# A change to a kernel

A Trainium2 kernel in raw Bass. Each change is traced through the code before it is run; then its result is given, and at the end why.

## The inputs

From the reference program:

~~~python
kernel_name = 'mk_gnn_ffn_d1_gnn_r32_0c6442'
~~~

The reference program's inputs, by name, type and shape:

~~~text
x: float32 [3125, 256]
src: int32 [53125]
dst: int32 [53125]
L0_gnn_W: float32 [256, 256]
L0_gnn_att_src: float32 [4, 64]
L0_gnn_att_dst: float32 [4, 64]
L0_gnn_bias: float32 [256]
L0_ffn_W_fx: float32 [256, 512]
L0_ffn_b_fx: float32 [512]
L0_ffn_W_x: float32 [256, 512]
L0_ffn_b_x: float32 [512]
L0_ffn_W_slice: float32 [64, 64]
L0_ffn_b_slice: float32 [64]
L0_ffn_W_q: float32 [64, 64]
L0_ffn_W_k: float32 [64, 64]
L0_ffn_W_v: float32 [64, 64]
L0_ffn_W_out: float32 [512, 256]
L0_ffn_b_out: float32 [256]
L0_ffn_temperature: float32 [1, 8, 1, 1]
~~~

## The kernel

This version passes the check below. Parts that the changes do not touch are left out, as marked.

~~~python
from contextlib import ExitStack
import concourse.bass as bass
from concourse import mybir
F32 = mybir.dt.float32
BF16 = mybir.dt.bfloat16
I32 = mybir.dt.int32
ALU = mybir.AluOpType
ACT = mybir.ActivationFunctionType
X = mybir.AxisListType.X
XY = mybir.AxisListType.XY
P = 128
ROW = 512
CPG = 8
GE = CPG * P
# ... lines 15 to 19 left out
    def add(self, ins):
        ins.then_inc(self.sem, 1)
        self.k += 1
    def wait(self):
        self.eng.wait_ge(self.sem, self.base + self.k)
# ... lines 25 to 27 left out
    def add(self, ins):
        ins.then_inc(self.sem, 1)
        self.k += 1
        return ins
    def wait(self):
        self.eng.wait_ge(self.sem, self.base + self.k)
def build(nc, x, src, dst, W, att_src, att_dst, gbias, W_fx, b_fx, W_x, b_x, W_slice, b_slice,
          W_q, W_k, W_v, W_out, b_out, temperature, out):
    N, D = x.shape
    E = src.shape[0]
    H, C = att_src.shape
# ... lines 39 to 41 left out
    NT = -(-N // P)
    LAST = N - (NT - 1) * P
    NG = -(-E // GE)
    NG += NG % 2
    ROWS = NG * GE // ROW
# ... lines 47 to 49 left out
    AW = D + 2 * H
    RPG = GE // ROW
    NB = 4
# ... lines 53 to 58 left out
    with ctx:
# ... lines 60 to 63 left out
        bank = [ctx.enter_context(nc.psum_tensor(f"bank{i}", [P, 512], F32)) for i in range(8)]
# ... lines 65 to 87 left out
        es, ed, esf, edf, emi, emf, Wx, WxT, attb, watt, uv, uu, su, ab, abr = (prep[k] for k in prep)
# ... lines 89 to 97 left out
        ident = sb("ident", [P, P])
# ... lines 99 to 103 left out
        Wg = sb("Wg", [P, 2, D + 2 * H])
# ... lines 105 to 119 left out
        idx = sb("idx", [P, ROWS * 4], I32)
        idxg = sb("idxg", [P, NB, CPG], I32)
        slot = sb("slot", [P, ROWS * 4], BF16)
        gmm = sb("gmm", [1, 2, NG])
        gi = sb("gi", [1, NG], I32)
        gblk = sb("gblk", [1, NG], I32)
        gmi = sb("gmi", [1, NG], I32)
        gmf = sb("gmf", [1, NG])
        mhi = sb("mhi", [P, NG])
        mlo = sb("mlo", [P, NG])
# ... lines 130 to 136 left out
        xn = sb("xn", [P, 2, D])
        xT = sb("xT", [P, 2, D])
        acc = sb("acc", [P, NT + 1, AW])
# ... lines 140 to 147 left out
        oh = sb("oh", [P, 2, CPG, P])
        tsa = sb("tsa", [P, 2, 2 * H * 3], BF16)
        tsl = sb("tsl", [P, 2, 2 * H * 3], BF16)
        abe = sb("abe", [P, 2, CPG, 2 * H])
        ee = sb("ee", [P, 2, CPG, 2 * H])
        we = sb("we", [P, 2, CPG, 2 * H])
# ... lines 154 to 168 left out
        idx_of = lambda k: idx[:, bass.ds(k, 1)]
# ... lines 170 to 184 left out
        thr_i = sb("thr_i", [1, NG + 2], I32)
        thr = sb("thr", [1, NG + 2])
        s_w = sem("s_w"); s_w2 = sem("s_w2"); s_es = sem("s_es"); s_ed = sem("s_ed")
# ... lines 188 to 190 left out
        s_gm = sem("s_gm"); s_gmT = sem("s_gmT"); s_idx = sem("s_idx"); s_flag = sem("s_flag")
        s_wxT = sem("s_wxT"); s_wxTc = sem("s_wxTc"); s_wl = sem("s_wl"); s_wlc = sem("s_wlc")
        s_var = sem("s_var"); s_sd = sem("s_sd"); s_xn = sem("s_xn"); s_xnT = sem("s_xnT"); s_xTc = sem("s_xTc")
        s_xp = sem("s_xp"); s_xpc = sem("s_xpc"); s_tab = sem("s_tab"); s_r2 = sem("s_r2"); s_r2T = sem("s_r2T")
        s_dg = sem("s_dg"); s_G = sem("s_G"); s_ea = sem("s_ea"); s_ex = sem("s_ex"); s_edge = sem("s_edge")
        s_gat = [sem(f"s_gat{i}") for i in range(NB)]
        s_db = [sem(f"s_db{i}") for i in range(2)]
        s_ot = sem("s_ot"); s_ts = sem("s_ts"); s_oh = sem("s_oh"); s_lk = sem("s_lk"); s_ab = sem("s_ab")
        s_sc = sem("s_sc"); s_ee = sem("s_ee"); s_wg = sem("s_wg"); s_sca = sem("s_sca"); s_mm = sem("s_mm"); s_mg = sem("s_mg")
        x_dst = sem("x_dst"); x_go = sem("x_go"); x_ix = sem("x_ix"); x_gat = [sem(f"x_gat{u}") for u in range(CPG)]; x_got = sem("x_got"); x_db = sem("x_db")
# ... lines 201 to 206 left out
        s_lg = sem("s_lg"); s_exl = sem("s_exl"); s_sw = sem("s_sw"); s_tok = sem("s_tok")
        s_swT = sem("s_swT"); s_swc = sem("s_swc")
        s_f = sem("s_f"); s_fp = sem("s_fp"); s_fa = sem("s_fa")
        s_cp = sem("s_cp"); s_y = sem("s_y"); s_yo = sem("s_yo")
# ... lines 211 to 231 stand in the diff
            return a.rearrange("p (h g) -> p h g", g=G)
        def over_slices(a):
            return a.unsqueeze(2).broadcast_to((a.shape[0], FH, G))
        def abs3(blk):
            return ab3[:, bass.ds(blk, 1), :, :].rearrange("p t e c -> p (t e c)")
        block = ctx.enter_context(nc.Block())
        @block.sync
        def _(sp):
            for i in range(XL - 1):
                a, b = i * XB, min((i + 1) * XB, NT - 1)
# ... lines 242 to 244 left out
            sp.dma_start(xs[0:LAST, NT - 1, :], x[(NT - 1) * P:N, :]).then_inc(s_x[XL - 1], 16)
# ... lines 246 to 256 left out
            def put(t):
                sp.wait_ge(s_xpc, t + 1)
                sp.dma_start(table[bass.ds(t * P, P), :], acc[:, bass.ds(t, 1), 0:TW]).then_inc(s_tab, 16)
            with sp.Fori(0, EDGE_AT) as t:
# ... lines 261 to 263 left out
            with sp.Fori(EDGE_AT, NT) as t:
                put(t)
            def spread_slots(g, b):
                if not isinstance(g, int) or g >= 2:
                    sp.wait_ge(s_ot, g - 1)
                sp.dma_start(db[:, b, :], slots_d.rearrange("(g r) c -> g (r c)", r=RPG)[bass.ds(g, 1), :]
# ... lines 270 to 273 left out
            with sp.If(general == 0):
                for g in range(NB):
                    spread_slots(g, g % 2)
                with sp.Fori(1, NG // NB) as i:
                    for u in range(NB):
                        spread_slots(NB * i + u, u % 2)
            with sp.Else():
                sp.dma_start(dst_d.rearrange("(r i) c -> r (i c)", i=4), edf[:, :]).then_inc(x_dst, 16)
                sp.wait_ge(x_dst, 16)
                with sp.Fori(0, 2 * NT) as n:
                    with sp.Fori(0, NCH) as k:
                        sp.wait_ge(x_go, n * NCH + k + 1)
                        sp.dma_start(xdst, dst_d[bass.ds(k, 1), :].broadcast_to((P, P))).then_inc(x_db, 16)
            def store(t, b, n):
                sp.wait_ge(s_yo, t + 1)
                sp.dma_start(out[bass.ds(t * P, n), :], y[0:n, b, :]).then_inc(s_st[b], 16)
            with sp.Fori(0, NT // 2) as i:
                for u in range(2):
                    store(2 * i + u, u, P)
            store(NT - 1, 0, LAST)
# ... lines 294 to 296 left out
        def _(pool):
            pool.memset(xs[:, NT - 1, :], 0.0).then_inc(s_pool, 1)
            pool.memset(ident[:, :], 0.0).then_inc(s_pool, 1)
            pool.iota(lane_i[:, :], pattern=[[0, 1]], base=0, channel_multiplier=1).then_inc(s_pool, 1)
            pool.iota(cols_i[:, :], pattern=[[1, P]], base=0, channel_multiplier=0).then_inc(s_pool, 1)
            pool.iota(thr_i[:, :], pattern=[[P, NG // 2 + 1], [0, 2]], base=P * (1 - TPI * TL), channel_multiplier=0).then_inc(s_thr, 1)
            pool.wait_ge(s_pool, 4)
            pool.wait_ge(s_thr, 1)
            pool.affine_select(out=ident[:, :], in_=ident[:, :], compare_op=ALU.not_equal, fill=1.0, base=0,
# ... lines 306 to 310 left out
            pool.memset(acc[:, NT, :], 0.0).then_inc(s_const, 1)
# ... lines 312 to 314 left out
            def gather(g, b):
                if not isinstance(g, int) or g >= NB:
                    pool.wait_ge(s_mm, g - NB + 1)
                pool.wait_ge(s_ix, g + 1)
                pool.sem_inc(s_turn, 1)
                for c in range(CPG):
                    pool.indirect_dma_start(
                        gt[:, b, c, :], None, table,
                        bass.IndirectOffsetOnAxis(idxg[:, b, c:c + 1], 0)).then_inc(s_gat[b], 16)
            pool.wait_ge(s_flag, 1)
            general = pool.value_load(flag[0:1, 0:1], min_val=0, max_val=1)
            with pool.If(general == 0):
                for g in range(NB):
                    gather(g, g)
                with pool.Fori(1, NG // NB) as i:
                    for u in range(NB):
                        gather(NB * i + u, u)
            with pool.Else():
                with pool.Fori(0, 2 * NT) as n:
                    with pool.Fori(0, NG) as m:
                        for u in range(CPG):
                            pool.wait_ge(x_ix, n * NCH + CPG * m + u + 1)
                            pool.sem_inc(x_turn, 1)
                            pool.indirect_dma_start(xrow, None, table, bass.IndirectOffsetOnAxis(idxg[:, 0, 0:1], 0)).then_inc(x_gat[u], 16)
                            pool.wait_ge(x_gat[u], 16 * (n * NG + m + 1))
                            pool.sem_inc(x_got, 1)
        @block.scalar
        def _(act):
            act.dma_start(Wg[:, :, 0:D], W.rearrange("(k p) n -> p k n", p=P)).then_inc(s_w, 16)
            for i, a in enumerate((att_src, att_dst)):
                act.dma_start(attb[:, i, :], a.rearrange("(a h) c -> a (h c)", a=1).broadcast_to((P, D))).then_inc(s_w, 16)
# ... lines 346 to 350 left out
            act.dma_start(gb[:, :], gbias.rearrange("(a n) -> a n", a=1).broadcast_to((P, D))).then_inc(s_wb, 16)
            act.dma_start(bo[:, :], b_out.rearrange("(a n) -> a n", a=1).broadcast_to((P, D))).then_inc(s_wb, 16)
            def deviation(i):
                act.wait_ge(s_var, i + 1)
# ... lines 355 to 369 stand in the diff
            for k in range(2):
                act.wait_ge(s_wxT, k + 1)
                act.copy(WxT[:, :, k * P:(k + 1) * P], bank[k][:, :].rearrange("p (j n) -> p j n", j=4)).then_inc(s_wxTc, 1)
            def half_a(t):
                act.wait_ge(s_rd, t + 1)
                for h in range(H):
                    last = act.activation(ELU[:, h * C:(h + 1) * C], flat(acc[:, bass.ds(t, 1), h * C:(h + 1) * C]), ACT.Copy, scale=rden[:, h:h + 1])
                last.then_inc(s_zz, 1)
            def elu(t):
                act.wait_ge(s_z, t + 1)
                act.activation(zr[:, :], z[:, :], ACT.Relu, scale=-1.0).then_inc(s_r, 1)
                act.wait_ge(s_r, t + 1)
                act.activation(ELU[:, 0:D], zr[:, :], ACT.Exp, scale=-1.0).then_inc(s_e, 1)
            def root(t, n):
                act.wait_ge(s_var2, t + 1)
                act.activation(sdf[:, 0:n], mvf[:, 0:n, 1], ACT.Sqrt).then_inc(s_sd2, 1)
# ... lines 386 to 398 stand in the diff
                                          accum_out=flat(nrt[:, bass.ds(t, 1), j:j + 1]))
                last.then_inc(s_swc, 1)
            def pick(g, u):
                act.copy(idxg[:, u, :], idx[:, bass.ds(g * CPG, CPG)]).then_inc(s_ix, 1)
            def rates(i, u):
                g, b = NB * i + u, u % 2
                if not (isinstance(i, int) and g < 2):
                    act.wait_ge(s_we, g - 1)
                act.wait_ge(s_gat[u], 16 * CPG * (i + 1))
                act.activation(ee[:, b, :, 0:H], gt[:, u, :, D:D + H], ACT.Exp, bias=nG[:, 0:1])
                act.activation(ee[:, b, :, H:2 * H], gt[:, u, :, D:D + H], ACT.Exp, bias=nG[:, 1:2], scale=0.2).then_inc(s_ee, 1)
            def scale(i, u):
                g = NB * i + u
                act.wait_ge(s_wg, g + 1)
                for c in range(CPG - ACH, CPG):
                    for h in range(H):
                        r = gt[:, u, c, h * C:(h + 1) * C]
                        last = act.activation(r, r, ACT.Copy, scale=gt[:, u, c, D + h:D + h + 1])
                last.then_inc(s_sca, 1)
            def iteration(i):
                for u in range(NB):
                    t = TPI * (i - TL) + u // 2
                    rates(i, u)
                    if not isinstance(i, int) or i < NI - 1:
                        pick(NB * (i + 1) + u, u)
                    if u % 2 == 0:
                        if runs(t):
                            half_a(t)
                        scale(i, u)
                        if runs(t - 3):
                            close(t - 3)
                        if runs(t):
                            elu(t)
                    else:
                        if runs(t - 2):
                            turn(t - 2)
                        scale(i, u)
                        if runs(t - 2):
# ... lines 437 to 469 stand in the diff
                    act.copy(idxg[:, 0, 0:1], idx_of(k)).then_inc(x_ix, 1)
                with act.Fori(0, NT) as j:
                    with act.Fori(0, NCH) as k:
# ... lines 473 to 475 left out
                    with act.Fori(0, NCH) as k:
# ... lines 477 to 479 left out
                def tiles(t, n, rows=P):
                    for k in range(n):
                        half_a(t + k)
                        elu(t + k)
                    root(t + n - 1, n)
                    for k in range(n):
                        turn(t + k)
                        exps(t + k)
                        close(t + k, rows)
                tiles(0, 2)
                with act.Fori(1, NT // 2) as i:
                    tiles(2 * i, 2)
                tiles(NT - 1, 1, LAST)
            for k in range(2):
                act.wait_ge(s_fp, 2 + k)
                act.copy(tokT[:, k, :], bank[4 + k][:, :]).then_inc(s_fa, 1)
            act.wait_ge(s_fp, 5)
            act.copy(qkv[:, 0, :], bank[1][0:G, :]).then_inc(s_fa, 1)
            act.wait_ge(s_f, 4)
            act.activation(at_e[:, :], at_s[:, :], ACT.Exp, scale=float(G) ** -0.5).then_inc(s_fa, 1)
            for k in range(2):
                act.wait_ge(s_fp, 9)
                act.copy(Z[:, 2 * k:2 * k + 2, :], bank[5 + k][:, :].rearrange("p (j n) -> p j n", j=2)).then_inc(s_fa, 1)
            def ffn2(t, b, n=P):
                if not isinstance(t, int) or t >= 2:
                    act.wait_ge(s_y, t - 1)
                act.copy(swb[:, b, :, 0:n], swT[:, :, bass.ds(t * P, n)]).then_inc(s_cp, 1)
            for t in range(2):
                ffn2(t, t)
            with act.Fori(1, NT // 2) as i:
                for u in range(2):
                    ffn2(2 * i + u, u)
            ffn2(NT - 1, 0, LAST)
# ... lines 513 to 525 stand in the diff
                for k in range(2):
# ... lines 527 to 537 stand in the diff
                nc.tensor.transpose(bank[0][:, i * ROWS:(i + 1) * ROWS], esf[:, i * P:(i + 1) * P], ident[0:ROWS, 0:ROWS])
                last = nc.tensor.transpose(bank[1][:, i * ROWS:(i + 1) * ROWS], emf[:, i * P:(i + 1) * P], ident[0:ROWS, 0:ROWS])
            last.then_inc(s_eT, 1)
            for i in range(2):
                last = nc.tensor.transpose(bank[2][0:1, i * ROWS:(i + 1) * ROWS], mm[:, i:i + 1], ident[0:ROWS, 0:ROWS])
# ... lines 543 to 548 stand in the diff
            mm_(bank[3][:, 0:NG], ones[0:1, :], gmf[:, :], start=True, stop=True).then_inc(s_gmT, 1)
            pe.wait_ge(s_r2, 1)
            nc.tensor.transpose(bank[5][0:2, 0:P], r2[:, :], ident[:, :]).then_inc(s_r2T, 1)
            pe.wait_ge(s_dg, 1)
# ... lines 553 to 555 left out
            for k in range(2):
                for j in range(4):
                    last = nc.tensor.transpose(bank[k][:, j * P:(j + 1) * P], Wx[:, k, j * P:(j + 1) * P], ident[:, :])
# ... lines 559 to 570 left out
            def lookup(i, u):
                g, b = NB * i + u, u % 2
                pe.wait_ge(s_ot, g + 1)
                pe.wait_ge(s_ts, g + 1)
                if not (isinstance(i, int) and g == 0):
                    pe.wait_ge(s_ab, g)
                for c in range(CPG):
                    last = mm_(LOOK[:, c * 24:(c + 1) * 24], ot[:, b, c * P:(c + 1) * P], tsl[:, b, :], start=True, stop=True)
                last.then_inc(s_lk, 1)
            def sums(i, u):
                g, b = NB * i + u, u % 2
                pe.wait_ge(s_oh, g + 1)
                pe.wait_ge(s_sc, g + 1)
                pe.wait_ge(s_sca, g + 1)
                if not (isinstance(i, int) and g == 0):
                    pe.wait_ge(s_mg, g)
# ... lines 587 to 595 stand in the diff
                last.then_inc(s_n2T, 1)
                mm_(LOGIT[:, :], onesb[:, :], blb[:, :], start=True, stop=False)
                pe.wait_ge(s_n2c, t + 1)
# ... lines 599 to 606 stand in the diff
                for j in range(4):
                    last = mm_(TOK[j], sw[0:n, j * P:(j + 1) * P], xn[0:n, b, :], start=(isinstance(t, int) and t == 0 and j % 2 == 0),
                               stop=(isinstance(t, int) and t == NT - 1), skip_group_check=True)
                last.then_inc(s_tok, 1)
            def iteration(i):
                for u in range(NB):
                    if not (isinstance(i, int) and i == NI - 1 and u == NB - 1):
                        lookup(i + (u + 1) // NB, (u + 1) % NB)
                    t = TPI * (i - TL) + u // 2
                    if u % 2 == 0 and runs(t - 3):
                        close(t - 3, (u // 2 + 1) % 2)
                    if u % 2 == 1 and runs(t - 2):
                        half_b(t - 2, u // 2)
# ... lines 620 to 622 left out
            with pe.If(general == 0):
                lookup(0, 0)
                for i in range(TL + 2):
                    iteration(i)
# ... lines 627 to 636 stand in the diff
                        pe.wait_ge(x_diag, NCH * j + k + 1)
                        mm_(bank[0][:, 0:H * P], ones[:, :], xdiag, start=True, stop=True).then_inc(x_bc, 1)
                    pe.wait_ge(x_self, j + 1)
                    pe.sem_inc(x_turn_p, 1)
                    with pe.Fori(0, NCH) as k:
                        pe.wait_ge(x_hot, NCH * j + k + 1)
                        mm_(bank[1][:, 0:2 * H], xhot, xtbl[:, :], start=True, stop=True)
                        nc.tensor.transpose(bank[2][:, 0:P], xhot, ident[:, :]).then_inc(x_lk, 1)
                        pe.wait_ge(x_rows, NCH * j + k + 1)
                        mm_(bank[3][:, 0:D + H], xhotT, xrow[:, 0:D + H], start=True, stop=True).then_inc(x_sum, 1)
                def tile(t, b, n=P):
                    half_b(t, b)
                    close(t, b, n)
                for t in range(2):
                    tile(t, t)
                with pe.Fori(1, NT // 2) as i:
                    for u in range(2):
                        tile(2 * i + u, u)
                tile(NT - 1, 0, LAST)
            pe.wait_ge(s_f, 1)
            pe.wait_ge(s_swc, NT)
            for j in range(4):
                last = nc.tensor.transpose(bank[7][0:1, j * P:(j + 1) * P], tokn[:, j, D:D + 1], ident[:, :])
            last.then_inc(s_fp, 1)
            for k in range(2):
                for j in range(4):
                    last = nc.tensor.transpose(bank[4 + k][:, j * P:(j + 1) * P], tokn[:, j, k * P:(k + 1) * P], ident[:, :])
# ... lines 664 to 668 left out
            for h in range(FH):
                s = slice(h * G, (h + 1) * G)
# ... lines 671 to 677 left out
            for h in range(FH):
                s = slice(h * G, (h + 1) * G)
# ... lines 680 to 683 left out
            for h in range(FH):
                s = slice(h * G, (h + 1) * G)
# ... lines 686 to 688 left out
            for h in range(FH):
                s = slice(h * G, (h + 1) * G)
                last = nc.tensor.transpose(bank[1][0:G, s], at_s[:, s], ident[0:G, 0:G])
# ... lines 692 to 694 left out
            for h in range(FH):
                s = slice(h * G, (h + 1) * G)
# ... lines 697 to 705 left out
            def ffn2(t, b, n=P):
                pe.wait_ge(s_cp, t + 1)
                if not isinstance(t, int) or t >= 2:
# ... lines 709 to 715 left out
            with pe.Fori(1, NT // 2) as i:
                for u in range(2):
                    ffn2(2 * i + u, u)
            ffn2(NT - 1, 0, LAST)
        @block.vector
        def _(v):
# ... lines 722 to 735 stand in the diff
                for t in tiles:
                    own.add(v.bn_stats(st[:, t, :], xs[:, t, :]))
                own.wait()
                for t in tiles:
                    own.add(v.bn_aggr(mv[:, t, :], st[:, t, :]))
                own.wait()
                v.tensor_scalar(mv[:, tiles_of(i), 1], mv[:, tiles_of(i), 1], EPS, None, ALU.add).then_inc(s_var, 1)
            def inverse(i):
                v.wait_ge(s_sd, i + 1)
                own.add(v.reciprocal(rstd[:, tiles_of(i)], rstd[:, tiles_of(i)]))
                own.wait()
            def norm(t, b):
# ... lines 748 to 756 stand in the diff
                own.add(v.tensor_copy(edf[:, :], ed[:, :]))
                v.wait_ge(s_es, 32)
                v.tensor_copy(esf[:, :], es[:, :]).then_inc(s_ef, 1)
                own.wait()
                v.tensor_copy(emf[:, :], emi[:, :]).then_inc(s_ef, 1)
                v.tensor_copy(emb[:, :], emi[:, :]).then_inc(s_ef, 1)
                v.tensor_reduce(mm[:, 0:1], edf[:, :], X, ALU.min).then_inc(s_ef, 1)
                v.tensor_reduce(mm[:, 1:2], edf[:, :], X, ALU.max).then_inc(s_ef, 1)
            def edge_chunks():
# ... lines 766 to 769 left out
                own.add(v.tensor_copy(idx[:, :].rearrange("p (q i) -> p q i", i=4), bank[0][:, 0:4 * ROWS].rearrange("p (i q) -> p q i", i=4)))
                own.add(v.tensor_copy(slot[:, :].rearrange("p (q i) -> p q i", i=4), bank[1][:, 0:4 * ROWS].rearrange("p (i q) -> p q i", i=4)))
                v.wait_ge(s_eT, 2)
                own.add(v.tensor_reduce(gmm[:, 0, :], bank[2][0:1, 0:ROWS].rearrange("p (g r) -> p g r", r=RPG), X, ALU.min))
                own.add(v.tensor_reduce(gmm[:, 1, :], bank[2][0:1, ROWS:2 * ROWS].rearrange("p (g r) -> p g r", r=RPG), X, ALU.max))
                own.wait()
                own.add(v.tensor_copy(gi[:, :], gmm[:, 0, :]))
                own.add(v.tensor_tensor(gmf[:, :], thr[:, 1:NG + 1], gmm[:, 0, :], ALU.subtract))
                own.add(v.tensor_tensor(gmm[:, 1, :], gmm[:, 1, :], gmm[:, 0, :], ALU.subtract))
                own.wait()
                own.add(v.tensor_reduce(flagf[:, 0:1], gmm[:, 1, :], X, ALU.max))
                own.add(v.tensor_reduce(flagf[:, 3:4], gmf[:, :], X, ALU.max))
                own.add(v.tensor_scalar(gblk[:, :], gi[:, :], 7, None, ALU.arith_shift_right))
                own.add(v.tensor_scalar(gmi[:, :], gi[:, :], P - 1, None, ALU.bitwise_and))
                own.wait()
                v.tensor_copy(gmf[:, :], gmi[:, :]).then_inc(s_gm, 1)
                v.sem_inc(s_idx, 1)
            moments(0)
# ... lines 788 to 805 stand in the diff
            own.add(v.tensor_reduce(r2[:, 0:1], a_src, XY, ALU.max))
            v.tensor_reduce(r2[:, 1:2], a_src, XY, ALU.min, negate=True).then_inc(s_r2, 1)
            own.wait()
            own.add(v.tensor_tensor(su[:, :, :], a_src, a_dst, ALU.add))
            own.wait()
            v.wait_ge(s_r2T, 1)
            own.add(v.tensor_reduce(g2[:, :], bank[5][0:2, 0:P], X, ALU.max))
            own.wait()
            v.tensor_scalar(dg2[:, :], ident[0:2, 0:2], g2[:, :], None, ALU.mult).then_inc(s_dg, 1)
            v.wait_ge(s_G, 1)
            own.add(v.tensor_copy(Gb[:, :], bank[6][:, 0:2]))
            own.add(v.scalar_tensor_tensor(su[:, :, :], su[:, :, :], 0.2, su[:, :, :], ALU.mult, ALU.max))
            own.wait()
            own.add(v.tensor_scalar(nG[:, 0:1], Gb[:, 0:1], -1.0, None, ALU.mult))
            own.add(v.tensor_scalar(nG[:, 1:2], Gb[:, 0:1], -0.2, None, ALU.mult))
# ... lines 821 to 830 left out
            own.add(v.scalar_tensor_tensor(uu[:, :, :], uu[:, :, :], 0.2, uu[:, :, :], ALU.mult, ALU.max))
            own.wait()
            own.add(v.scalar_tensor_tensor(uv[:, :, H:2 * H], uv[:, :, 0:H], 0.2, uu[:, :, :], ALU.mult, ALU.subtract))
# ... lines 834 to 837 left out
            own.add(v.tensor_scalar(mhi[:, :], bank[3][:, 0:NG], lane[:, :], None, ALU.is_le))
            own.add(v.tensor_scalar(mlo[:, :], bank[3][:, 0:NG], lane[:, :], None, ALU.is_gt))
            own.wait()
            v.sem_inc(s_edge, 1)
            def slice_weights():
# ... lines 843 to 850 left out
                for k in range(2):
                    for o in range(2):
                        last = v.tensor_tensor(Wl[:, k, :].rearrange("p (j o g) -> p o j g", o=2, g=G)[:, o],
                                               bank[2 + k + 2 * o][:, 0:HG // 2].rearrange("p (j g) -> p j g", g=G),
                                               it2[:, o].unsqueeze(2).broadcast_to((P, FH // 2, G)), ALU.mult)
# ... lines 856 to 859 left out
                own.add(v.tensor_tensor(by_head(bl[:, :]), by_head(bl[:, :]), over_slices(itemp[0:1, :]), ALU.mult))
# ... lines 861 to 872 left out
            def a1(t):
                v.reciprocal(rden[:, :], flat(acc[:, bass.ds(t, 1), D:D + H])).then_inc(s_rd, 1)
            def a2(t):
                v.wait_ge(s_zz, t + 1)
                v.tensor_tensor(z[:, :], ELU[:, 0:D], gb[:, :], ALU.add).then_inc(s_z, 1)
            def a3(t, k, step):
                o = Own(v, s_ownA, t * 4 + step)
                xt = flat(xs[:, bass.ds(t, 1), :])
                if step == 0:
                    v.wait_ge(s_e, t + 1)
                    o.add(v.scalar_tensor_tensor(ELU[:, 0:D], z[:, :], 0.0, ELU[:, 0:D], ALU.max, ALU.add))
                    return
                o.wait()
                if step == 1:
                    o.add(v.scalar_tensor_tensor(xt, ELU[:, 0:D], -1.0, xt, ALU.add, ALU.add))
                if step == 2:
                    v.sem_inc(s_turn_v, 1)
                    o.add(v.bn_stats(stf[:, :], xt))
                if step == 3:
                    v.sem_inc(s_turn_v, 1)
                    o.add(v.bn_aggr(mvf[:, k, :], stf[:, :]))
                if step == 4:
                    v.tensor_scalar(mvf[:, k, 1:2], mvf[:, k, 1:2], EPS, None, ALU.add).then_inc(s_var2, 1)
            def b0(p, n):
                v.wait_ge(s_sd2, p + 1)
                v.reciprocal(sdf[:, 0:n], sdf[:, 0:n]).then_inc(s_rs, 1)
                v.wait_ge(s_rs, p + 1)
            def b1(t, b, k):
                if not isinstance(t, int) or t >= 2:
# ... lines 902 to 911 stand in the diff
                o.wait()
                if not (isinstance(t, int) and t == 0):
                    v.wait_ge(s_tok, t)
                v.tensor_tensor(by_head(sw[:, :]), by_head(LOGIT[:, :]), over_slices(sm[:, :]), ALU.mult).then_inc(s_sw, 1)
            def quick():
# ... lines 917 to 929 left out
                xp4 = acc[:, 0:NT, 0:D].rearrange("p t (h c) -> p t h c", c=C)
                for t in range(NT):
                    mine.add(v.tensor_tensor(xp4[:, t], xp4[:, t], wself[:, t].unsqueeze(2).broadcast_to((P, H, C)), ALU.mult))
                mine.wait()
                block_of = {}
                def hot(i, u):
                    g, b = NB * i + u, u % 2
                    first = isinstance(i, int) and g < 2
                    blk = v.value_load(gblk[0:1, bass.ds(g, 1)], min_val=0, max_val=NT - 1)
                    block_of[u] = blk
                    v.wait_ge(s_db[b], 16 * (NB // 2 * i + u // 2 + 1))
                    if not first:
                        v.wait_ge(s_lk, g - 1)
                    v.tensor_scalar(tsa[:, b, :], abs3(blk), mhi[:, bass.ds(g, 1)], None, ALU.mult).then_inc(s_ta, 1)
                    v.tensor_scalar(ot[:, b, :], db[:, b, :], lane[:, :], None, ALU.is_equal).then_inc(s_ot, 1)
                    v.wait_ge(s_ta, g + 1)
                    v.scalar_tensor_tensor(tsl[:, b, :], abs3(blk + 1), mlo[:, bass.ds(g, 1)], tsa[:, b, :],
                                           ALU.mult, ALU.add).then_inc(s_ts, 1)
                def hot2(i, u):
                    g, b = NB * i + u, u % 2
                    if not (isinstance(i, int) and g < 2):
                        v.wait_ge(s_mm, g - 1)
                    v.tensor_tensor(oh[:, b, :, :], cols[:, :].unsqueeze(1).broadcast_to((P, CPG, P)),
                                    slot[:, bass.ds(g * CPG, CPG)].unsqueeze(2).broadcast_to((P, CPG, P)), ALU.is_equal).then_inc(s_oh, 1)
                def weigh(i, u, t=None):
                    g, b = NB * i + u, u % 2
                    v.wait_ge(s_lk, g + 1)
                    v.tensor_reduce(abe[:, b, :, :], LOOK[:, 0:CPG * 24].rearrange("p (c e k) -> p c e k", c=CPG, k=3), X, ALU.add).then_inc(s_ab, 1)
                    v.wait_ge(s_ee, g + 1)
                    v.wait_ge(s_ab, g + 1)
                    v.tensor_tensor(we[:, b, :, :], abe[:, b, :, :], ee[:, b, :, :], ALU.mult).then_inc(s_we, 1)
                    v.wait_ge(s_we, g + 1)
                    wp = WP[:, b * 32:b * 32 + CPG * H].rearrange("p (c h) -> p c h", h=H)
# ... lines 963 to 965 left out
                    for c in range(CPG - ACH):
                        r = gt[:, u, c, 0:D].rearrange("p (h k) -> p h k", k=C)
                        last = v.tensor_tensor(r, r, wp[:, c, :].unsqueeze(2).broadcast_to((P, H, C)), ALU.mult)
                        if c == CPG - ACH - 1:
                            last.then_inc(s_sc, 1)
                        if t is not None:
                            a3(t, u // 2, c)
                def merge(i, u, blk=None):
                    g, b = NB * i + u, u % 2
                    if blk is None:
                        blk = v.value_load(gblk[0:1, bass.ds(g, 1)], min_val=0, max_val=NT - 1)
                    v.wait_ge(s_mm, g + 1)
                    if not (isinstance(i, int) and g == 0):
                        v.wait_ge(s_mg, g)
                    for m, k in ((mhi, 0), (mlo, 1)):
                        a = flat(acc[:, bass.ds(blk + k, 1), 0:D + H])
                        last = v.scalar_tensor_tensor(a, SUMS[:, 0:D + H], m[:, bass.ds(g, 1)], a, ALU.mult, ALU.add)
                    last.then_inc(s_mg, 1)
                def iteration(i):
                    for u in range(NB):
                        more = not (isinstance(i, int) and i == NI - 1 and u == NB - 1)
                        t = TPI * (i - TL) + u // 2
                        k = u // 2
                        if u % 2 == 0 and runs(t):
                            a1(t)
                        if more:
                            hot(i + (u + 1) // NB, (u + 1) % NB)
                        if u % 2 == 0 and runs(t - 3):
                            b3(t - 3)
                        weigh(i, u, t if u % 2 == 1 and runs(t) else None)
                        if u % 2 == 0 and runs(t):
                            a2(t)
                        if u > 0 or not (isinstance(i, int) and i == 0):
                            merge(i - (u == 0), (u - 1) % NB, block_of[u - 1] if u >= 2 else None)
                        if u % 2 == 0 and runs(t - 2):
                            if k == 0:
                                b0(i - TL - 1, 2)
                            b1(t - 2, k, k)
                        if more:
                            hot2(i + (u + 1) // NB, (u + 1) % NB)
                        if u % 2 == 1 and runs(t - 2):
                            b2(t - 2)
                hot(0, 0)
                hot2(0, 0)
                for i in range(TL + 2):
                    iteration(i)
# ... lines 1012 to 1037 stand in the diff
                xown = Own(v, x_own, 0)
                def at(base, n):
                    xown.base, xown.k = base, 0
                v.wait_ge(s_tab, 16 * NT)
# ... lines 1042 to 1047 left out
                def leaky(a):
                    xown.add(v.tensor_scalar(xs2[:, :], a, 0.2, None, ALU.mult))
# ... lines 1050 to 1052 left out
                with v.Fori(0, NT) as j:
                    acc_j = flat(acc[:, bass.ds(j, 1), :])
# ... lines 1055 to 1062 left out
                    with v.Fori(0, NCH) as k:
# ... lines 1064 to 1067 left out
                        for h in range(H):
                            last = v.tensor_scalar(xdiag[:, h, :], ident[:, :], xrow[:, D + h:D + h + 1], None, ALU.mult)
                        last.then_inc(x_diag, 1)
                        xown.wait()
                        xown.add(v.tensor_scalar(xpen, xhot, -1.0, BIG, ALU.add, ALU.mult))
# ... lines 1073 to 1077 left out
                        xown.add(v.tensor_reduce(xred[:, :], xtmp, X, ALU.max))
                        xown.wait()
                        v.tensor_tensor(xmax[:, :], xmax[:, :], xred[:, :], ALU.max).then_inc(x_go, 1)
                        assert xown.k == K1
# ... lines 1082 to 1090 left out
                    for h in range(H):
                        last = v.tensor_scalar(acc_j[:, h * C:(h + 1) * C], acc_j[:, h * C:(h + 1) * C], xw[:, h:h + 1], None, ALU.mult)
# ... lines 1093 to 1096 left out
                    with v.Fori(0, NCH) as k:
# ... lines 1098 to 1110 left out
                        for h in range(H):
                            xown.add(v.tensor_scalar(xrow[:, h * C:(h + 1) * C], xrow[:, h * C:(h + 1) * C], xw[:, h:h + 1], None, ALU.mult))
# ... lines 1113 to 1115 left out
                        assert xown.k == K2
# ... lines 1117 to 1124 left out
            with v.Else():
                general_path()
                def tiles(p, n):
                    for k in range(n):
                        a1(2 * p + k)
                        a2(2 * p + k)
# ... lines 1131 to 1142 left out
            v.wait_ge(s_swc, NT)
# ... lines 1144 to 1169 left out
            v.tensor_tensor(by_head(at_s[:, :]), by_head(at_e[:, :]), over_slices(amx[:, 1, :]), ALU.mult).then_inc(s_f, 1)
# ... lines 1171 to 1176 left out
            def ffn2(t, b, n=P):
# ... lines 1178 to 1180 left out
                v.tensor_tensor(y[0:n, b, :], bank[b][0:n, 0:D], flat(xs[0:n, bass.ds(t, 1), :]), ALU.add).then_inc(s_yo, 1)
# ... lines 1182 to 1185 left out
            with v.Fori(1, NT // 2) as i:
                for u in range(2):
# ... lines 1188 to 1190 left out
                    v.tensor_tensor(y[:, u, :], bank[u][:, 0:D], flat(xs[:, bass.ds(t, 1), :]), ALU.add).then_inc(s_yo, 1)
# ... lines 1192 to 1211 left out
~~~

## The check

Each version is built for the chip and then run in the instruction-level simulator with its race detector on. The run must end, and the outputs must be finite and agree with the reference within bounds. A version can fail by a data race, a semaphore race, a deadlock, NaN or inf, wrong values, a read of memory that it has not written, or a refusal by the build. The simulator fills memory that was never written with NaN and refuses most reads of bytes that still belong to an earlier tile. The race detector takes semaphore waits and drains, with what follows from them, as order. Queue order serves between TensorE's matmuls and transposes, except in the row-tile case below; on another engine it does not order a compute instruction's write after an earlier compute instruction's read, whatever the distance. It also counts as data races, when nothing orders them, two engines on one PSUM bank and 32-partition quadrant, reads included; two matmuls from different row tiles of one tiling mode into one bank and quadrant; and two Pool instructions in which different Q7 cores both read or both write the same 16 partitions, the cores being counted from each operand's start partition. A wait on an engine's compute instruction covers its earlier compute instructions. Most reads of SBUF or PSUM bytes last written under another tensor's name are refused, padding included.

## Change 1, to the kernel above

~~~diff
--- before.py
+++ after.py
@@ -211,21 +211,25 @@
         s_st = [sem(f"s_st{i}") for i in range(2)]
         s_dv = sem("s_dv"); s_ix = sem("s_ix"); s_quick = sem("s_quick"); s_pad = sem("s_pad"); s_turn = sem("s_turn"); s_turn_v = sem("s_turn_v"); s_var2 = sem("s_var2"); s_rs = sem("s_rs"); s_own = sem("s_own"); s_bn = sem("s_bn"); s_ta = sem("s_ta"); s_we = sem("s_we"); s_wp = sem("s_wp"); s_wb = sem("s_wb"); s_watt = sem("s_watt")
         s_kc = sem("s_kc"); s_os = sem("s_os")
-        pT = bank[4]
+        pT = (bank[4], bank[7])
         TOK = [bank[j // 2][:, (j % 2) * D:(j % 2 + 1) * D] for j in range(4)]
         SUMS, LOOK, WP, LOGIT, ELU, TR = (bank[i] for i in (2, 3, 4, 5, 6, 7))
         TL = 2
         NI = NG // NB
         TPI = NB // 2
         IN_LOOP = TPI * (NI - TL)
+        assert NT - IN_LOOP == 3 and IN_LOOP % 2 == 0
         XB = 6
         XL = -(-(NT - 1) // XB) + 1
         EDGE_AT = 2 * (NT // 4)
         wself = bank[7][:, 0:NT * H].rearrange("p (t h) -> p t h", h=H)
+        first_of = [i * XB for i in range(XL - 1)] + [NT - 1, NT]
         def tiles_of(i):
-            return slice(i * XB, (i + 1) * XB) if i < XL - 1 else slice(NT - 1, NT)
+            return slice(first_of[i], first_of[i + 1])
         def flat(a):
             return a.rearrange("p a b -> p (a b)")
+        def logits_of(t):
+            return LOGIT if t % 2 == 0 else SUMS
         def runs(t):
             return not isinstance(t, int) or t >= 0
         def by_head(a):
@@ -355,15 +359,22 @@
                 act.activation(rstd[:, tiles_of(i)], mv[:, tiles_of(i), 1], ACT.Sqrt).then_inc(s_sd, 1)
             def evac_xT(t, b):
                 act.wait_ge(s_xnT, t + 1)
-                act.copy(xT[:, b, :], pT[:, b * D:(b + 1) * D]).then_inc(s_xTc, 1)
+                act.copy(xT[:, b, :], pT[b][:, 0:D]).then_inc(s_xTc, 1)
+            def take(t, b):
+                act.wait_ge(s_xp, t + 1)
+                act.copy(flat(acc[:, bass.ds(t, 1), :]), bank[5 + b][:, 0:AW]).then_inc(s_xpc, 1)
             deviation(0)
+            evac_xT(0, 0)
             for i in range(XL):
-                with act.Fori(max(0, (XB * i - 4) // 2), min(NT // 2, (XB * (i + 1) - 4) // 2)) as k:
+                with act.Fori(max(0, first_of[i] - 4) // 2, (first_of[i + 1] - 4) // 2 if i < XL - 1 else NT // 2) as k:
                     for u in range(2):
-                        evac_xT(2 * k + u, u)
+                        evac_xT(2 * k + u + 1, 1 - u)
+                        take(2 * k + u, u)
                 if i + 1 < XL:
                     deviation(i + 1)
-            evac_xT(NT - 1, 0)
+            take(NT - 1, 0)
+            act.wait_ge(s_idx, 1)
+            act.copy(idxg[:, :, :].rearrange("p b c -> p (b c)"), idx[:, 0:NB * CPG]).then_inc(s_ix, NB)
             act.wait_ge(s_ea, 1)
             act.activation(ab[:, :, :], uv[:, :, :], ACT.Exp).then_inc(s_ex, 1)
             act.activation(wself, su[:, :, :], ACT.Exp).then_inc(s_ex, 1)
@@ -386,13 +397,13 @@
             def turn(t):
                 act.wait_ge(s_n2T, t + 1)
                 act.copy(xTf[:, :], TR[:, 0:D]).then_inc(s_n2c, 1)
-            def exps(t):
+            def exps(t, LOGIT=LOGIT):
                 act.wait_ge(s_nm, t + 1)
                 for h in range(FH):
                     s = slice(h * G, (h + 1) * G)
                     last = act.activation(LOGIT[:, s], LOGIT[:, s], ACT.Exp, bias=mx[:, h:h + 1], accum_out=sm[:, h:h + 1])
                 last.then_inc(s_exl, 1)
-            def close(t, n=P):
+            def close(t, n=P, TR=TR):
                 act.wait_ge(s_swT, t + 1)
                 for j in range(4):
                     last = act.activation(swT[:, j, bass.ds(t * P, n)], TR[:, j * P:j * P + n], ACT.Copy,
@@ -437,33 +448,38 @@
                             exps(t - 2)
                         if u == NB - 1 and runs(t):
                             root(t, 2)
-            act.wait_ge(s_idx, 1)
             act.wait_ge(s_flag, 1)
             general = act.value_load(flag[0:1, 0:1], min_val=0, max_val=1)
             with act.If(general == 0):
-                for u in range(NB):
-                    pick(u, u)
                 for i in range(TL + 2):
                     iteration(i)
                 with act.Fori(TL + 2, NI - 1) as i:
                     iteration(i)
                 iteration(NI - 1)
-                half_a(IN_LOOP)
-                close(IN_LOOP - 3)
-                for t in range(IN_LOOP, NT):
-                    elu(t)
-                    if t - 2 < IN_LOOP:
-                        turn(t - 2)
-                        exps(t - 2)
-                    if t + 1 < NT:
-                        half_a(t + 1)
-                    if t - 2 < IN_LOOP:
-                        close(t - 2)
-                root(NT - 1, NT - IN_LOOP)
-                for t in range(IN_LOOP, NT):
-                    turn(t)
-                    exps(t)
-                    close(t, P if t < NT - 1 else LAST)
+                t = IN_LOOP
+                turn(t - 2)
+                close(t - 3, TR=LOOK)
+                half_a(t)
+                exps(t - 2, logits_of(t - 2))
+                elu(t)
+                turn(t - 1)
+                half_a(t + 1)
+                close(t - 2, TR=LOOK)
+                exps(t - 1, logits_of(t - 1))
+                elu(t + 1)
+                half_a(t + 2)
+                close(t - 1, TR=LOOK)
+                elu(t + 2)
+                root(t + 2, 3)
+                turn(t)
+                turn(t + 1)
+                exps(t, logits_of(t))
+                close(t, TR=LOOK)
+                exps(t + 1, logits_of(t + 1))
+                turn(t + 2)
+                exps(t + 2, logits_of(t + 2))
+                close(t + 1, TR=LOOK)
+                close(t + 2, LAST, TR=LOOK)
             with act.Else():
                 def pick1(q, k):
                     act.wait_ge(x_go, q + 1)
@@ -513,13 +529,14 @@
         @block.tensor
         def _(pe):
             mm_ = nc.tensor.matmul
-            def proj(t, b):
+            def turn(t, b):
                 pe.wait_ge(s_xn, t + 1)
                 if not isinstance(t, int) or t >= 2:
                     pe.wait_ge(s_xTc, t - 1)
                 for k in range(2):
-                    last = nc.tensor.transpose(pT[:, b * D + k * P:b * D + (k + 1) * P], xn[:, b, k * P:(k + 1) * P], ident[:, :])
+                    last = nc.tensor.transpose(pT[b][:, k * P:(k + 1) * P], xn[:, b, k * P:(k + 1) * P], ident[:, :])
                 last.then_inc(s_xnT, 1)
+            def proj(t, b):
                 pe.wait_ge(s_xTc, t + 1)
                 if not isinstance(t, int) or t >= 2:
                     pe.wait_ge(s_xpc, t - 1)
@@ -527,11 +544,15 @@
                     last = mm_(bank[5 + b][:, 0:AW], xT[:, b, k * P:(k + 1) * P], Wg[:, k, :], start=(k == 0), stop=(k == 1))
                 last.then_inc(s_xp, 1)
             pe.wait_ge(s_const, 4)
+            turn(0, 0)
+            turn(1, 1)
             pe.wait_ge(s_watt, 2)
-            for t in range(2):
-                proj(t, t)
+            proj(0, 0)
+            turn(2, 0)
+            proj(1, 1)
             with pe.Fori(1, EDGE_AT // 2) as i:
                 for u in range(2):
+                    turn(2 * i + u + 1, 1 - u)
                     proj(2 * i + u, u)
             pe.wait_ge(s_ef, 5)
             for i in range(4):
@@ -543,6 +564,7 @@
             last.then_inc(s_eT, 1)
             with pe.Fori(EDGE_AT // 2, NT // 2) as i:
                 for u in range(2):
+                    turn(2 * i + u + 1, 1 - u)
                     proj(2 * i + u, u)
             proj(NT - 1, 0)
             pe.wait_ge(s_gm, 1)
@@ -587,9 +609,9 @@
                 for c in range(CPG):
                     last = mm_(SUMS[:, 0:D + H], oh[:, b, c, :], gt[:, u, c, 0:D + H], start=(c == 0), stop=(c == CPG - 1))
                 last.then_inc(s_mm, 1)
-            def half_b(t, b):
+            def half_b(t, b, LOGIT=LOGIT, own_bank=False):
                 pe.wait_ge(s_n2, t + 1)
-                if not (isinstance(t, int) and t == 0):
+                if not own_bank and not (isinstance(t, int) and t == 0):
                     pe.wait_ge(s_swc, t)
                 for k in range(2):
                     last = nc.tensor.transpose(TR[:, k * P:(k + 1) * P], xn[:, b, k * P:(k + 1) * P], ident[:, :])
@@ -599,8 +621,10 @@
                 for k in range(2):
                     last = mm_(LOGIT[:, :], xTf[:, k * P:(k + 1) * P], Wl[:, k, :], start=False, stop=(k == 1))
                 last.then_inc(s_lg, 1)
-            def close(t, b, n=P):
+            def close(t, b, n=P, TR=TR):
                 pe.wait_ge(s_sw, t + 1)
+                if TR is LOOK:
+                    pe.wait_ge(s_swc, t)
                 for j in range(4):
                     last = nc.tensor.transpose(TR[:, j * P:(j + 1) * P], sw[:, j * P:(j + 1) * P], ident[:, :])
                 last.then_inc(s_swT, 1)
@@ -627,10 +651,18 @@
                 with pe.Fori(TL + 2, NI - 1) as i:
                     iteration(i)
                 iteration(NI - 1)
-                close(IN_LOOP - 3, (IN_LOOP - 3) % 2)
-                for t in range(IN_LOOP - 2, NT):
-                    half_b(t, t % 2)
-                    close(t, t % 2, P if t < NT - 1 else LAST)
+                pe.wait_ge(s_ab, NG)
+                close(IN_LOOP - 3, 1, TR=LOOK)
+                half_b(IN_LOOP - 2, 0, logits_of(IN_LOOP - 2), True)
+                pe.wait_ge(s_mg, NG)
+                half_b(IN_LOOP - 1, 1, logits_of(IN_LOOP - 1), True)
+                close(IN_LOOP - 2, 0, TR=LOOK)
+                close(IN_LOOP - 1, 1, TR=LOOK)
+                half_b(IN_LOOP, 0, logits_of(IN_LOOP), True)
+                for t in range(IN_LOOP, NT):
+                    if t + 1 < NT:
+                        half_b(t + 1, (t + 1) % 2, logits_of(t + 1), True)
+                    close(t, t % 2, P if t < NT - 1 else LAST, TR=LOOK)
             with pe.Else():
                 with pe.Fori(0, NT) as j:
                     with pe.Fori(0, NCH) as k:
@@ -722,14 +754,15 @@
             own = Chain(v, s_dv)
             v.memset(ed[PAD_BASE:ROWS, :], N).then_inc(s_pad, 1)
             v.memset(es[PAD_BASE:ROWS, :], 0).then_inc(s_pad, 1)
-            v.wait_ge(s_w, 16 * 3)
-            for i in range(2):
-                for k in range(2):
-                    own.add(v.tensor_tensor(watt[:, k, :], Wg[:, k, 0:D], attb[:, i, :], ALU.mult))
-                own.wait()
-                v.tensor_reduce(Wg[:, :, D + i * H:D + (i + 1) * H],
-                                watt[:, :, :].rearrange("p k (h c) -> p k h c", c=C), X, ALU.add).then_inc(s_watt, 1)
-                v.wait_ge(s_watt, i + 1)
+            def attention_weights():
+                v.wait_ge(s_w, 16 * 3)
+                for i in range(2):
+                    for k in range(2):
+                        own.add(v.tensor_tensor(watt[:, k, :], Wg[:, k, 0:D], attb[:, i, :], ALU.mult))
+                    own.wait()
+                    v.tensor_reduce(Wg[:, :, D + i * H:D + (i + 1) * H],
+                                    watt[:, :, :].rearrange("p k (h c) -> p k h c", c=C), X, ALU.add).then_inc(s_watt, 1)
+                    v.wait_ge(s_watt, i + 1)
             def moments(i):
                 tiles = range(NT)[tiles_of(i)]
                 v.wait_ge(s_x[i], 16)
@@ -748,9 +781,6 @@
                 if t >= 2:
                     v.wait_ge(s_xnT, t - 1)
                 v.tensor_scalar(xn[:, b, 0:D], xs[:, t, :], mv[:, t, 0:1], rstd[:, t:t + 1], ALU.subtract, ALU.mult).then_inc(s_xn, 1)
-            def take(t, b):
-                v.wait_ge(s_xp, t + 1)
-                v.tensor_copy(acc[:, t, :], bank[5 + b][:, 0:AW]).then_inc(s_xpc, 1)
             def edge_rows():
                 v.wait_ge(s_ed, 32)
                 own.add(v.tensor_scalar(emi[:, :], ed[:, :], P - 1, None, ALU.bitwise_and))
@@ -788,18 +818,17 @@
             inverse(0)
             for t in range(NT):
                 norm(t, t % 2)
-                if t >= 2:
-                    take(t - 2, t % 2)
-                if t % XB == 1 and t // XB + 1 < XL:
-                    moments(t // XB + 1)
+                if t == 1:
+                    attention_weights()
+                for i in range(1, XL):
+                    if t == first_of[i] - 5:
+                        moments(i)
+                    if t == first_of[i] - 1:
+                        inverse(i)
                 if t == EDGE_AT:
                     edge_rows()
-                if t % XB == XB - 1:
-                    inverse(t // XB + 1)
                 if t == NT - 5:
                     edge_chunks()
-            take(NT - 2, 1)
-            take(NT - 1, 0)
             v.wait_ge(s_xpc, NT)
             a_src = acc[:, 0:NT, D:D + H]
             a_dst = acc[:, 0:NT, D + H:D + 2 * H]
@@ -902,10 +931,10 @@
                     v.wait_ge(s_tok, t - 1)
                 v.tensor_scalar(xn[:, b, :], flat(xs[:, bass.ds(t, 1), :]), mvf[:, k, 0:1], sdf[:, k:k + 1],
                                 ALU.subtract, ALU.mult).then_inc(s_n2, 1)
-            def b2(t):
+            def b2(t, LOGIT=LOGIT):
                 v.wait_ge(s_lg, t + 1)
                 v.tensor_reduce(mx[:, :], by_head(LOGIT[:, :]), X, ALU.max, negate=True).then_inc(s_nm, 1)
-            def b3(t):
+            def b3(t, LOGIT=LOGIT):
                 o = Own(v, s_ownB, t)
                 v.wait_ge(s_exl, t + 1)
                 o.add(v.reciprocal(sm[:, :], sm[:, :]))
@@ -1012,26 +1041,39 @@
                 with v.Fori(TL + 2, NI - 1) as i:
                     iteration(i)
                 iteration(NI - 1)
+                t = IN_LOOP
+                b3(t - 3)
+                b0(NI - TL - 1, 2)
+                b1(t - 2, 0, 0)
                 merge(NI - 1, NB - 1)
                 v.wait_ge(s_mg, NG)
-                b3(IN_LOOP - 3)
-                b0(NI - TL - 1, 2)
-                for t in range(IN_LOOP, NT):
-                    k = t - IN_LOOP
-                    a1(t)
-                    if t - 2 < IN_LOOP:
-                        b1(t - 2, k, k)
-                    a2(t)
-                    for step in range(5):
-                        a3(t, k, step)
-                    if t - 2 < IN_LOOP:
-                        b2(t - 2)
-                        b3(t - 2)
-                b0(NI - TL, NT - IN_LOOP)
-                for t in range(IN_LOOP, NT):
-                    b1(t, t % 2, t - IN_LOOP)
-                    b2(t)
-                    b3(t)
+                a1(t)
+                b2(t - 2, logits_of(t - 2))
+                a2(t)
+                b1(t - 1, 1, 1)
+                for step in range(5):
+                    a3(t, 0, step)
+                a1(t + 1)
+                b3(t - 2, logits_of(t - 2))
+                a2(t + 1)
+                b2(t - 1, logits_of(t - 1))
+                for step in range(5):
+                    a3(t + 1, 1, step)
+                a1(t + 2)
+                b3(t - 1, logits_of(t - 1))
+                a2(t + 2)
+                for step in range(5):
+                    a3(t + 2, 2, step)
+                b0(NI - TL, 3)
+                b1(t, 0, 0)
+                b1(t + 1, 1, 1)
+                b2(t, logits_of(t))
+                b3(t, logits_of(t))
+                b2(t + 1, logits_of(t + 1))
+                b1(t + 2, 0, 2)
+                b3(t + 1, logits_of(t + 1))
+                b2(t + 2, logits_of(t + 2))
+                b3(t + 2, logits_of(t + 2))
             def general_path():
                 K1, K2, KB = 4, 9, 11
                 PB = (K1 + K2) * NCH + KB
~~~

### Trace

1. Hunks in order.
 - Setup: `pT` becomes banks 4 and 7. An assert fixes `NT - IN_LOOP == 3` with `IN_LOOP` even. `first_of` and `logits_of` are new (even tiles bank 5, odd tiles bank 2).
 - ScalarE prelude: `take` moves here from VectorE, `evac_xT` runs one tile ahead, and one copy fills all of `idxg` with `.then_inc(s_ix, NB)`.
 - ScalarE `exps` and `close` gain bank parameters, the four `pick` calls go, and the tail is reordered.
 - TensorE: `turn` is split from `proj`, `half_b` may skip its `s_swc` wait, and `close` with LOOK waits `s_swc >= t`. The tail is new.
 - - VectorE: `attention_weights` runs after `norm(1)`, the conditions for moments and inverses are rewritten, `take` is removed, and the tail is reordered.

2. Do the prelude ranges cover every tile? NT is odd because IN_LOOP is even. ScalarE runs `evac_xT(0)`, then i=0 gives k in [0,1): evac 1, take 0, evac 2, take 1. i=1 gives k in [1,4): evac 3..8, take 2..7. The last chunk runs k from (NT-5)/2 to (NT-1)/2, so evac ends at NT-1 and take at NT-2; `take(NT-1, 0)` finishes. All bounds but the last, `NT // 2`, are even before halving. TensorE's last `turn(2 * i + u + 1, 1 - u)` is tile NT-1. Covered once each.

3. Prelude deadlock? `inverse(i)` sits after `norm(first_of[i]-1)` and needs `deviation(i)`, which ScalarE reaches after evac of tile first_of[i]-4 and take of first_of[i]-5. Those need norms already issued and `s_watt` 2, raised after `norm(1)`. For i=1: evac 2 needs `norm(2)`, take 1 needs `proj(1)`, and VectorE blocks only at t=5. For the last chunk moments are at t=NT-6, deviation follows evac NT-5, and the inverse is at NT-2. `edge_rows` comes after `norm(EDGE_AT)`, which `turn(EDGE_AT)` needs before TensorE waits `s_ef` 5. No cycle.

4. Prelude hazards. `pT[b]`: `turn(t)` waits `s_xTc >= t-1`, which is evac of t-2. The other parity is another bank, so TensorE and ScalarE do not meet. `xT[b]`: evac t overwrites what `proj(t-2)` read. The TensorE order is turn 0, turn 1, proj 0, turn 2, proj 1, turn 3; `turn(t)` follows `proj(t-2)`, and evac's `s_xnT >= t+1` covers it. Banks 5/6: `proj(t)` waits `s_xpc >= t-1`, now raised by ScalarE's read. `xn[b]`: `norm` keeps `s_xnT >= t-1`. The shape `flat(acc[...])` is [P, AW], equal to the bank slice.

5. The removed VectorE takes carried `s_xp` waits. What relied on them? Later VectorE reads of `acc` follow `v.wait_ge(s_xpc, NT)`. The bank 5 transpose of `r2` waits `s_r2`, raised after that wait. `wself` in bank 7 is written after `s_ea`, hence after all prelude transposes.

6. `idxg` copy: `idx[:, 0:32]` is written by VectorE with `own.wait()` before `v.sem_inc(s_idx, 1)`; the destination is 4 x 8 columns, the same mapping as the four picks. `s_ix` goes 0 to 4 at once; gathers 0..3 wait for 1..4, and the next pick gives 5. Pool still waits `s_flag`; where `s_tab` is waited on the quick path is in left-out lines. Is an increment of 4 legal? The Trainium skill's overview says compute semaphores go by 1, though it describes no check that refuses more. This stays a small doubt.

7. Tail, with T = IN_LOOP. Left by the loop: close through T-4, half_b and exps through T-3, b3 through T-4, and `root` for T-1. On LOOK, TensorE waits `s_ab >= NG`, the last VectorE read. `close(T-3)` waits `s_sw >= T-2` and `s_swc >= T-3`. The latter also frees bank 7 from ScalarE's `close(T-4)`.

8. Is the skipped `s_swc` wait in `half_b` safe? Bank 7 now holds only `xn` transposes. Each previous one is read by ScalarE `turn`, whose `s_n2c` the previous `half_b` awaited. Bank 5 for T-2: `b3(T-3)` is covered by `s_sw`. Bank 2 for T-1: `s_mg >= NG` covers merge. T on bank 5 follows `close(T-2)`; T+1 on bank 2 follows `close(T-1)`; T+2 on bank 5 follows `close(T)`, each with its `s_sw` wait. Closed in every trip.

9. LOOK reuse: `close(t)` waits `s_swc >= t`, so ScalarE has read the previous tile. TensorE on bank 7 or 2 never meets ScalarE on bank 3 or 5.

10. Single buffers. `mx`: each `b2` follows the previous tile's `b3`, which waited `s_exl`. `sm`: `exps(t)` waits `s_nm >= t+1`, and that `b2` follows `b3(t-1)`. `sw`: the shown wait is `s_tok >= t`. `xTf`: ScalarE waits `s_n2T`, issued after the previous matmuls. `rden`: `a1(T+1)` follows `a2(T)`, which waited `s_zz`. `z`: `a2(T+1)` follows all of `a3(T)`. ELU: `half_a(T+1)` waits on `a1(T+1)`, issued after `a3(T)`. `acc` tile T: `v.wait_ge(s_mg, NG)` precedes `a1(t)`.

11. `mvf` and `sdf` on VectorE: queue order does not cover a write after a read. `a3(T,0,3)` writes `mvf[:, 0]`, read by `b1(T-2,0,0)`; its `o.wait()` waits on a bn_stats issued after that `b1`, which covers it. The same holds for `b1(T-1,1,1)` and `a3(T+1,1,...)`. `root(T+2,3)` waits `s_var2 >= T+3`, after both. `xn[0]` in `b1(T+2,0,2)` waits `s_tok >= T+1`, which is `close(T)`.

12. Tail deadlock? First part. VectorE: b3(T-3), b1(T-2), merge, a1(T). ScalarE: turn(T-2), close(T-3), half_a(T), exps(T-2), elu(T), turn(T-1). `turn(T-2)` needs TensorE after `close(T-3)`, satisfied by b3(T-3). `b2(T-2)` needs only `turn(T-2)`. `b1(T-1)` needs `close(T-3)`. `close(T-2)` on TensorE follows `half_b(T-1)`, which needs `turn(T-1)`, before close(T-2) on ScalarE.

13. Middle and last part. `b3(T-2)` needs `exps(T-2)`; `exps(T-1)` needs `b2(T-1)`, which needs `half_a(T+1)`, earlier on ScalarE. Last: TensorE half_b(T), half_b(T+1), close(T), half_b(T+2), close(T+1), close(T+2). ScalarE turns T and T+1 before exps T, matching. `b1(T+2)` needs `close(T)`, which needs `b3(T)`, earlier on VectorE. `exps(T+2)` before `close(T+1)` needs `b2(T+2)`, hence `turn(T+2)` and `b3(T+1)`, both reachable.

14. Counts: `b0(NI - TL, 3)` waits `s_sd2` for NI-1; the loop has NI-2 roots and the tail one. Tile parities match banks, since T is even: T-3 uses xn slot 1, T-2 slot 0, T+2 slot 0. `b2`, `exps` and `b3` of T-3 all used LOGIT, consistent with the loop.

15. Weighing: no fault appears in the printed lines. The riskiest new access is `half_b` writing SUMS for odd tiles with its `s_swc` wait skipped; `pe.wait_ge(s_mg, NG)` and the `s_sw` wait in `close` close it. The residual doubt is `.then_inc(s_ix, NB)` at the build, then the left-out lines. The forecast is a pass.

Verdict before the run: it passes the check (chance of passing: 83 in 100).

### Result

The version passed the check.

## Why change 1 passed

A near version failed with a data race:

~~~text
PsumBankConflict: PSUM bank conflict (core 0): Activation READ(bank4) and the earlier PE WRITE(bank4) both use PSUM bank 4, partitions 0-31, and nothing orders them: the earlier instruction is PE instruction #4 and engine Activation is only synchronized with PE instructions through #2.
Prior Instruction I-2138 :  PE Matmult out=[dt.float32@bank4_set+384:[[512, 128], [1, 128]]] in=[dt.float32@ident_set:[[128, 128], [1, 128]], dt.float32@xn_set+384:[[512, 128], [1, 128]]] start_tensor_calc=True stop_tensor_calc=True is_transpose=True tile_size=(128, 128) tile_position=(0, 0)  update:S[s_xnT]++1
[cut]
~~~

From that version to this one:

~~~diff
--- before.py
+++ after.py
@@ -212,5 +212,5 @@
         s_dv = sem("s_dv"); s_ix = sem("s_ix"); s_quick = sem("s_quick"); s_pad = sem("s_pad"); s_turn = sem("s_turn"); s_turn_v = sem("s_turn_v"); s_var2 = sem("s_var2"); s_rs = sem("s_rs"); s_own = sem("s_own"); s_bn = sem("s_bn"); s_ta = sem("s_ta"); s_we = sem("s_we"); s_wp = sem("s_wp"); s_wb = sem("s_wb"); s_watt = sem("s_watt")
         s_kc = sem("s_kc"); s_os = sem("s_os")
-        pT = bank[4]
+        pT = (bank[4], bank[7])
         TOK = [bank[j // 2][:, (j % 2) * D:(j % 2 + 1) * D] for j in range(4)]
         SUMS, LOOK, WP, LOGIT, ELU, TR = (bank[i] for i in (2, 3, 4, 5, 6, 7))
@@ -360,5 +360,5 @@
             def evac_xT(t, b):
                 act.wait_ge(s_xnT, t + 1)
-                act.copy(xT[:, b, :], pT[:, b * D:(b + 1) * D]).then_inc(s_xTc, 1)
+                act.copy(xT[:, b, :], pT[b][:, 0:D]).then_inc(s_xTc, 1)
             def take(t, b):
                 act.wait_ge(s_xp, t + 1)
@@ -535,5 +535,5 @@
                     pe.wait_ge(s_xTc, t - 1)
                 for k in range(2):
-                    last = nc.tensor.transpose(pT[:, b * D + k * P:b * D + (k + 1) * P], xn[:, b, k * P:(k + 1) * P], ident[:, :])
+                    last = nc.tensor.transpose(pT[b][:, k * P:(k + 1) * P], xn[:, b, k * P:(k + 1) * P], ident[:, :])
                 last.then_inc(s_xnT, 1)
             def proj(t, b):
~~~

`turn` now runs one tile ahead of `proj`, so TensorE writes the next tile's transposes while ScalarE may still be reading the current ones. `evac_xT(0, 0)` waits only for `s_xnT` 1, and `turn(1, 1)` has no wait on `s_xTc`, since `t >= 2` is false.

In the near version both parities were column halves of `bank[4]`. Its message shows this: PE instruction #4, output `bank4_set+384`, is the second transpose of `turn(1, 1)`. Activation was synchronized only through #2, the end of `turn(0, 0)`. Disjoint columns did not help, because the rule goes by bank and 32-partition quadrant. The message states it, and so does the Trainium skill's PSUM page.

`pT = (bank[4], bank[7])` with `pT[b]` puts the tile ahead in another bank. A reuse of the same parity is held by `pe.wait_ge(s_xTc, t - 1)`, which is the copy of tile t-2. The kernel before the change kept a single bank safely. There the transposes of t+1 came after `pe.wait_ge(s_xTc, t + 1)` inside `proj(t, b)`, so ScalarE had already read tile t.

Bank 7 is free in the prelude, because `wself` is written there only after the `s_ea` wait.

The trace in hindsight. The forecast was right. Step 4 decided it: `s_xTc >= t-1` orders the same parity, and "The other parity is another bank" removes the overlap that broke the near version.

Step 3 is false where it says "VectorE blocks only at t=5". `norm` already waits at t=2, on `s_xnT` 1, and `attention_weights` waits on `s_w` after `norm(1)`. Those waits need only earlier work, so its finding of no cycle stands.

The doubt in step 6 about `.then_inc(s_ix, NB)` is settled for the build and the simulator only; a chip was not run. Step 5 leans on left-out lines for who raises `s_ea`, and step 6 leaves the quick path's `s_tab` wait to left-out lines.

To carry over. When a TensorE producer is moved one tile ahead of its ScalarE reader, check that the two buffers lie in different PSUM banks, not just in different columns, and that each bank's reuse waits for the read of its previous tile.
